# A change to a kernel

A Trainium2 kernel in raw Bass. Each change is traced through the code before it is run; then its result is given, and at the end why.

## The inputs

The reference program's inputs, by name, type and shape:

~~~text
x: float32 [16, 512, 128]
adj: float32 [512, 512]
L0_gnn_Wg0: float32 [128, 128]
L0_gnn_bg0: float32 [128]
L0_gnn_Wg1: float32 [128, 128]
L0_gnn_bg1: float32 [128]
L0_gnn_Wih: float32 [4, 512, 128]
L0_gnn_Whh: float32 [4, 512, 128]
L0_gnn_bih: float32 [4, 512]
L0_gnn_bhh: float32 [4, 512]
L1_gnn_alpha_train: float32 [512]
L1_gnn_w: float32 [128, 128]
L1_gnn_d: float32 [128]
L1_gnn_fc_in_w: float32 [128, 128]
L1_gnn_fc_in_b: float32 [128]
L2_gnn_W1: float32 [128, 128]
L2_gnn_b1: float32 [128]
L2_gnn_W2: float32 [128, 128]
L2_gnn_b2: float32 [128]
L3_gnn_W_lin: float32 [128, 128]
L3_gnn_W_val: float32 [128, 128]
L3_gnn_a: float32 [4, 32]
L3_gnn_W_out: float32 [128, 128]
L3_gnn_src: int32 [256]
L3_gnn_dst: int32 [256]
~~~

## The kernel

This version passes the check below. Parts that the changes do not touch are left out, as marked.

~~~python
from contextlib import ExitStack
import concourse.bass as bass
import numpy as np
from concourse import mybir
F32 = mybir.dt.float32
I32 = mybir.dt.int32
ALU = mybir.AluOpType
ACT = mybir.ActivationFunctionType
AX = mybir.AxisListType
ds = bass.ds
P = 128
N = 512
C = N // P
B = 16
D = 128
# ... lines 16 to 18 left out
    def __init__(self, eng, sem, lag=0):
        self.eng, self.sem, self.lag, self.n = eng, sem, lag, 0
# ... lines 21 to 28 left out
    def wait(self, back=0):
# ... lines 30 to 41 left out
def take(eng, sem, n=1):
    eng.wait_ge(sem, n)
    eng.sem_inc(sem, -n)
def allocators(nc, ctx):
    def sb(name, shape, dt=F32):
        return ctx.enter_context(nc.sbuf_tensor(name, shape, dt))
    def ps(name, shape, dt=F32):
        return ctx.enter_context(nc.psum_tensor(name, shape, dt))
    def sem(name):
        return ctx.enter_context(nc.semaphore(name))
    return sb, ps, sem
def laplacian(nc, k, adj):
    with ExitStack() as ctx:
        sb, ps, sem = allocators(nc, ctx)
# ... lines 56 to 74 left out
        def _(pool):
            link = Link(pool, pool_link)
            link(pool.memset(k.ones[:], 1.0))
            pool.affine_select(out=k.ident[:], in_=k.ones[:], compare_op=ALU.is_equal, fill=0.0, base=0,
# ... lines 79 to 84 left out
        def _(pe):
            pe.wait_ge(adj_loaded, 16)
            pe.wait_ge(consts, 3)
            for c in range(C):
                if c >= 2:
                    pe.wait_ge(turn_used, c - 1)
                for r in range(C):
                    last = pe.transpose(turned[:, c % 2, r * P:(r + 1) * P],
                                        k.adj[:, r, c * P:(c + 1) * P], k.ident[:])
                last.then_inc(turn_ready, 1)
            pe.wait_ge(diag_ready, C)
            for c in range(C):
                last = pe.matmul(dinv_row[:, c * P:(c + 1) * P], k.ones[:], dsel[:, c, :], start=True, stop=True)
# ... lines 98 to 103 left out
        def _(dve):
# ... lines 105 to 109 left out
            for c in range(C):
                link(dve.tensor_tensor(dsel[:, c, :], k.adj[:, c, c * P:(c + 1) * P], k.ident[:], ALU.mult))
# ... lines 112 to 130 left out
            for c in range(C):
                dve.tensor_scalar(dsel[:, c, :], k.ident[:], inv[:, c:c + 1], None, ALU.mult).then_inc(diag_ready, 1)
# ... lines 133 to 139 left out
            for c in range(C):
                here = k.neg[:, c, c * P:(c + 1) * P]
                link(dve.scalar_tensor_tensor(out=here, in0=k.ident[:], scalar=tmp[:, c:c + 1], in1=here,
                                              op0=ALU.mult, op1=ALU.add))
NB = 32
def tridiagonal(nc, k):
    with ExitStack() as ctx:
        sb, ps, sem = allocators(nc, ctx)
# ... lines 148 to 207 left out
        sgn, q, nb, half, tau, tau2, hk, v1, tv1 = (sc[:, i:i + 1] for i in range(9))
# ... lines 209 to 236 left out
        def _(pe):
            def panel(c0, base, steps):
# ... lines 239 to 241 left out
                def norm_sums():
                    take(pe, xx_ready)
                    pe.matmul(totals[:, 0:2], k.ones[:], xx_sum[:], start=True, stop=True).then_inc(sums_ready, 1)
                for _, count, h in steps_of(steps):
                    with pe.Fori(0, count) as _:
# ... lines 247 to 250 left out
                        for c in range(c0, C):
                            last = pe.matmul(pairs(coef, h), xezv[:, 0, c:c + 1].broadcast_to([P, P]), wv(c, h),
# ... lines 253 to 256 left out
                        for c in near:
                            last = pe.matmul(pairs(row_e, h), xezv[:, 1, c:c + 1].broadcast_to([P, P]), wv(c, h),
# ... lines 259 to 268 left out
                        pe.matmul(totals[:, 2:4], k.ones[:], pp_sum[:], start=True, stop=True).then_inc(dot_ready, 1)
                take(pe, grown)
                for i in range(2):
                    for c in range(c0, C):
                        last = pe.transpose(change[:, i, c * P:(c + 1) * P], window(c, i), k.ident[:])
# ... lines 274 to 280 left out
            for c in range(C):
                pe.matmul(change[:, 0, c * P:(c + 1) * P], k.ones[:], first[:, c, 0:P], start=True, stop=True)
            pe.matmul(change[:, 1, 0:P], k.ones[:], first[:, 0, P:2 * P], start=True, stop=True).then_inc(set_up, 1)
        @block.scalar
        def _(act):
            link = Link(act, act_link)
            act.wait_ge(set_up, 5)
            act.nop().then_inc(v_kept, 1)
            def panel(c0, base, steps):
                v = xezv[:, 3, c0:C]
                with act.Fori(0, steps) as j:
                    row = base + j
                    take(act, sums_ready)
                    act.activation(root[:], square, ACT.Sqrt, bias=tiny[:]).then_inc(root_ready, 1)
                    take(act, tau_ready)
                    act.copy(vwv[:, c0:C, ds(j, 1), 0:3:2].rearrange("p c o t -> p c (o t)"),
                             v.unsqueeze(2).broadcast_to([P, C - c0, 2])).then_inc(v_spread, 1)
                    link(act.activation(k.off[:, ds(row, 1)], nb, ACT.Copy, scale=-1.0))
                    link(act.copy(k.tau[:, ds(row, 1)], tau))
                    link(act.copy(k.refl[:, c0:C, ds(row, 1)], v.unsqueeze(2)))
                    act.nop().then_inc(v_kept, 1)
                    link.restart()
                take(act, turned_ready)
                act.copy(wv_t[:, c0 * P:N], change[:, 1, c0 * P:N]).then_inc(sides_ready, 1)
            panels(act, panel)
        @block.vector
        def _(dve):
# ... lines 308 to 312 left out
            def panel(c0, base, steps):
# ... lines 314 to 318 left out
                def scaled(out, h, row):
                    return dve.tensor_tensor(out[:, c0:C, 0:2 * h].rearrange("p c (j t) -> p c j t", t=2),
                                             vwv[:, c0:C, 0:h, 0:2],
                                             pairs(row, h).unsqueeze(1).broadcast_to([P, n, h, 2]), ALU.mult)
                link.start(dve.memset(vwv[:], 0.0))
                link.start(dve.tensor_copy(e, flat(first[:, c0:C, ds(base, 1)])))
                link.start(dve.tensor_tensor(x, flat(A[:, c0:C, ds(base, 1)]), flat(below[:, c0:C, ds(base, 1)]), ALU.mult))
                link(dve.tensor_copy(a_parts[0], a))
                dve.nop().then_inc(grown, 1)
                dve.nop().then_inc(x_ready, 1)
# ... lines 329 to 331 left out
                dve.nop().then_inc(panel_clear, 1)
                link.restart()
                def step(j, h):
                    row = base + j
                    link.start(dve.tensor_tensor(xx[:, :, c0:C], xezv[:, 0:2, c0:C],
                                                 xezv[:, 0:1, c0:C].broadcast_to([P, 2, n]), ALU.mult))
# ... lines 338 to 357 left out
                    link.start(dve.tensor_tensor(half, alpha, nb, ALU.mult))
# ... lines 359 to 361 left out
                    link.start(dve.tensor_scalar(half, half, square, TINY, ALU.add, ALU.max))
# ... lines 363 to 365 left out
                    link.start(dve.reciprocal(tau, half))
# ... lines 367 to 374 left out
                    link.start(dve.tensor_tensor(ae[:, c0:C], flat(A[:, c0:C, ds(row + 1, 1)]), corr[:, c0:C], ALU.subtract))
# ... lines 376 to 382 left out
                    link(dve.tensor_tensor(pp[:, :, c0:C], xezv[:, 2:4, c0:C],
                                           p[:, c0:C].unsqueeze(1).broadcast_to([P, 2, n]), ALU.mult))
                    dve.tensor_reduce(pp_sum[:], pp[:, :, c0:C], AX.X, ALU.add).then_inc(pp_ready, 1)
                    dve.nop().then_inc(tau_ready, 1)
                    link.start(dve.scalar_tensor_tensor(out=tp[:, c0:C], in0=p[:, c0:C], scalar=tau,
                                                        in1=flat(below[:, c0:C, ds(row, 1)]), op0=ALU.mult, op1=ALU.mult))
                    link(dve.tensor_copy(e, flat(first[:, c0:C, ds(row + 1, 1)])))
                    link.start(dve.scalar_tensor_tensor(out=base_x[:, c0:C], in0=tp[:, c0:C], scalar=v1, in1=ae[:, c0:C],
                                                        op0=ALU.mult, op1=ALU.subtract))
                    link(dve.scalar_tensor_tensor(out=tau_v[:, c0:C], in0=v, scalar=tau,
                                                  in1=flat(below[:, c0:C, ds(row + 1, 1)]), op0=ALU.mult, op1=ALU.mult))
                    link.start(dve.tensor_tensor(base_x[:, c0:C], base_x[:, c0:C], flat(below[:, c0:C, ds(row + 1, 1)]),
# ... lines 395 to 402 left out
                    dve.scalar_tensor_tensor(out=vwv[:, c0:C, ds(j, 1), 1:2].rearrange("p c o t -> p (c o t)"), in0=v,
                                             scalar=hk, in1=tp[:, c0:C], op0=ALU.mult, op1=ALU.add).then_inc(grown, 1)
                    link.wait()
                    dve.nop().then_inc(x_ready, 1)
                for start, count, h in steps_of(steps):
                    unroll = 4 if count % 4 == 0 else 2
                    with dve.Fori(0, count // unroll) as j:
                        for u in range(unroll):
                            step(j * unroll + (start + u), h)
# ... lines 412 to 419 left out
            for c in range(C):
                link(dve.tensor_tensor(first[:, c, 0:P], A[:, c, c * P:(c + 1) * P], k.ident[:], ALU.mult))
            link(dve.tensor_scalar(first[:, 0, P:2 * P], k.ident[:], A[:, C - 1, N - 2:N - 1], None, ALU.mult))
            dve.nop().then_inc(set_up, 1)
# ... lines 424 to 430 left out
def eigenvalues(nc, k):
# ... lines 432 to 435 left out
    with ExitStack() as ctx:
        sb, ps, sem = allocators(nc, ctx)
# ... lines 438 to 478 left out
        def _(pool):
            pool.nop().then_inc(poly_free, 2)
# ... lines 481 to 488 left out
        def _(act):
            act.nop().then_inc(prod_free, 2)
# ... lines 491 to 497 left out
        def _(pe):
            pe.nop().then_inc(sign_free, 2)
# ... lines 500 to 513 left out
            for g in range(C):
                for h in range(2):
                    last = pe.matmul(all_passed[:, g:g + 1], passed[:, h, g * P:(g + 1) * P], k.ones[:, 0:1],
# ... lines 517 to 521 left out
        def _(dve):
            link = Link(dve, dve_link)
            dve.memset(zero[:], 0.0).then_inc(set_up, 1)
            dve.tensor_copy(identb[:], k.ident[:]).then_inc(set_up, 1)
# ... lines 526 to 528 left out
            for way, src in ((0, k.off[:, 0:H - 1]), (1, k.off[:, H:N - 1][:, ::-1])):
                link(dve.scalar_tensor_tensor(out=off2[:, way, 1:H], in0=src, scalar=-1.0, in1=src,
# ... lines 531 to 547 left out
            dve.nop().then_inc(total_clear, 1)
# ... lines 549 to 551 left out
            def sweep():
# ... lines 553 to 555 left out
                with dve.Fori(0, H // BLOCK // 4) as i:
                    for turn in range(4):
                        b = turn % 2
                        for s in range(BLOCK):
                            row = i * (4 * BLOCK) + (turn * BLOCK + s)
                            last = s == BLOCK - 1
                            for way in range(2):
                                pair(dve.scalar_tensor_tensor(out=term[:, way, :], in0=flat, scalar=rows[:, way, ds(row, 1)],
# ... lines 564 to 567 left out
                            for way in range(2):
                                pair(dve.scalar_tensor_tensor(out=poly[:, b, way, s + 2, :], in0=poly[:, b, way, s, :],
                                                              scalar=off2[:, way, ds(row, 1)], in1=term[:, way, :],
# ... lines 571 to 576 left out
                        dve.nop().then_inc(poly_full, 1)
                        newest = poly[:, b, :, BLOCK:BLOCK + 2, :]
                        take(dve, poly_free)
                        pair.now(dve.tensor_tensor(poly[:, 1 - b, :, 0:2, :], newest,
                                                   size[:].bitcast(F32).unsqueeze(2).broadcast_to([P, 2, 2, L]), ALU.mult))
# ... lines 582 to 597 left out
                dve.nop().then_inc(total_clear, 1)
# ... lines 599 to 605 left out
            dve.nop().then_inc(passed_ready, 1)
# ... lines 607 to 610 left out
            with dve.Fori(0, ROUNDS) as _:
                link(dve.tensor_scalar(width[:], width[:], 1.0 / (CUTS + 1), None, ALU.mult))
                link(dve.tensor_scalar(steps[:], k.iota[:, 1:CUTS + 1], width[:], None, ALU.mult))
                link(dve.tensor_tensor(cut[:], steps[:].unsqueeze(1).broadcast_to([P, C, CUTS]),
                                       k.lam[:].unsqueeze(2).broadcast_to([P, C, CUTS]), ALU.add))
                link.restart()
                sweep()
                link(dve.tensor_tensor(fewer[:], count[:].rearrange("p (g j) -> p g j", g=C),
                                       need[:].unsqueeze(2).broadcast_to([P, C, CUTS]), ALU.is_ge))
                link(dve.tensor_reduce(moved[:], fewer[:], AX.X, ALU.add))
                link(dve.scalar_tensor_tensor(out=k.lam[:], in0=moved[:], scalar=width[:], in1=k.lam[:],
                                              op0=ALU.mult, op1=ALU.add))
                link.restart()
            link(dve.tensor_scalar(width[:], width[:], 0.5, None, ALU.mult))
            link(dve.tensor_scalar(k.lam[:], k.lam[:], width[:], None, ALU.add))
STEPS = 8
def diffusion_terms(nc, k):
    dt = 1.0 / STEPS
    from math import comb
    with ExitStack() as ctx:
        sb, ps, sem = allocators(nc, ctx)
        half = sb("half", [P, N])
        keep = sb("keep", [P, N])
        scaled = sb("scaled_w", [P, D])
        W = sb("W", [P, D])
        power = sb("power", [P, STEPS + 1, D])
        pi = sb("pi", [P, STEPS + 1, D])
        dcol = sb("dcol", [P, 1])
        S, q, M = k.S, k.M, k.M
        bank = ps("diff_ps", [P, 8, N])
        sig = sem("alpha_sig")
        pe_done = sem("df_pe")
        dve_link = sem("df_dve")
        block = ctx.enter_context(nc.Block())
        ready = [0]
        @block.vector
        def _(dve):
            link = Link(dve, dve_link)
            dve.wait_ge(sig, 1)
            link(dve.tensor_scalar(half[:], half[:], 0.5 * dt, None, ALU.mult))
            link(dve.tensor_tensor(S[:], k.adj_t[:], half[:].unsqueeze(1).broadcast_to([P, C, N]), ALU.mult))
            link(dve.tensor_scalar(keep[:], half[:], -1.0, 1.0 - dt, ALU.mult, ALU.add))
            for c in range(C):
                here = slice(c * P, (c + 1) * P)
                link(dve.tensor_tensor(keep[:, here], keep[:, here], k.ident[:], ALU.mult))
                link(dve.tensor_tensor(S[:, c, here], S[:, c, here], keep[:, here], ALU.add))
            link(dve.tensor_scalar(dcol[:], k.cols[:, 34:35], 0.0, 1.0, ALU.max, ALU.min))
            link(dve.tensor_scalar(scaled[:], k.sq_t[:, 0, :], dcol[:], dt, ALU.mult, ALU.mult))
            link(dve.tensor_copy(power[:, 0, :], k.ident[:]))
            ready.append(link.n)
            dve.wait_ge(pe_done, 1)
            link(dve.tensor_copy(W[:], bank[:, 0, 0:D]))
            link(dve.tensor_copy(power[:, 1, :], W[:]))
            ready.append(link.n)
            for j in range(2, STEPS + 1):
                dve.wait_ge(pe_done, j)
                link(dve.tensor_copy(power[:, j, :], bank[:, j % 2, 0:D]))
                ready.append(link.n)
            for i in range(STEPS + 1):
                link(dve.tensor_scalar(pi[:, i, :], power[:, STEPS - i, :], float(comb(STEPS, i)), None, ALU.mult))
            link(dve.memset(q[:], 0.0))
            for n in range(STEPS):
                for i in range(STEPS - n):
                    link(dve.scalar_tensor_tensor(out=q[:, i, :], in0=power[:, n, :], scalar=dt * comb(n + i, i),
                                                  in1=q[:, i, :], op0=ALU.mult, op1=ALU.add))
            ready.append(link.n)
            dve.wait_ge(pe_done, STEPS + 1)
            for i in range(STEPS + 1):
                link(dve.tensor_tensor(M[:, i, :], bank[:, 2 + i // 4, (i % 4) * D:(i % 4 + 1) * D], q[:, i, :], ALU.add))
                link(dve.tensor_copy(k.r[:, i, :], bank[0:1, 5 + i // 4, (i % 4) * D:(i % 4 + 1) * D]))
            link(dve.tensor_tensor(M[:, 0, :], M[:, 0, :], k.ident[:], ALU.add))
        @block.scalar
        def _(act):
            act.activation(half[:], k.alpha[:], ACT.Sigmoid).then_inc(sig, 1)
        @block.tensor
        def _(pe):
            pe.wait_ge(dve_link, ready[1])
            pe.matmul(bank[:, 0, 0:D], k.sq_t[:, 0, :], scaled[:], start=True, stop=True).then_inc(pe_done, 1)
            for j in range(2, STEPS + 1):
                pe.wait_ge(dve_link, ready[j])
                pe.matmul(bank[:, j % 2, 0:D], W[:], power[:, j - 1, :], start=True, stop=True).then_inc(pe_done, 1)
            pe.wait_ge(dve_link, ready[STEPS + 2])
            for i in range(STEPS + 1):
                pe.matmul(bank[:, 2 + i // 4, (i % 4) * D:(i % 4 + 1) * D], k.w[:, 4, :], pi[:, i, :], start=True, stop=True)
                last = pe.matmul(bank[0:1, 5 + i // 4, (i % 4) * D:(i % 4 + 1) * D], k.cols[:, 33:34], pi[:, i, :],
                                 start=True, stop=True)
            last.then_inc(pe_done, 1)
def vectors_and_diffusion(nc, k):
# ... lines 699 to 704 stand in the diff
        piv = sb("piv", [P, N, 2, C])
        sq = sb("sq", [P, N, 2])
        rec = sb("rec", [P, 2, C])
        gam, mask = k.adj, k.u
        low = sb("low", [P, C])
        norm = sb("norm", [P, C])
        root = sb("vroot", [P, C])
        s = sb("s", [P, 24, C])
        one = sb("one", [P, 16])
        root_ready = sem("vroot_ready")
        norm_ready = sem("norm_ready")
        top_ready = sem("top_ready")
        tops_ready = sem("tops_ready")
        dve_link = sem("vec_dve_link")
        block = ctx.enter_context(nc.Block())
        @block.gpsimd
        def _(pool):
            pool.wait_ge(top_ready, 1)
            pool.partition_all_reduce(one[:, 1:2], one[:, 0:1], P, bass.bass_isa.ReduceOp.max).then_inc(tops_ready, 1)
        @block.tensor
# ... lines 725 to 747 stand in the diff
                step(half, STEPS - 1, 0)
# ... lines 749 to 755 stand in the diff
                for j in range(8):
                    g, nt = half * 2 + j // C, j % C
# ... lines 758 to 764 stand in the diff
                with act.Fori(0, (STEPS - 2) // 2 - half) as _:
                    evacuate(half, 0)
                    evacuate(half, 1)
                if half:
                    evacuate(half, 0)
                    act.wait_ge(norm_ready, 1)
                    act.activation(root[:], norm[:], ACT.Sqrt).then_inc(root_ready, 1)
                    evacuate(half, 1)
                evacuate(half, None)
        @block.vector
        def _(dve):
            link = Link(dve, dve_link)
            link(dve.tensor_tensor(k.work[:, 0:N], k.off[:], k.off[:], ALU.mult))
            link(dve.tensor_scalar(k.work[:, 0:N], k.work[:, 0:N], 1e-36, -1.0, ALU.max, ALU.mult))
            link(dve.memset(sq[:], 0.0))
            link(dve.tensor_copy(sq[:, 1:N, 0], k.work[:, 0:N - 1]))
            link(dve.tensor_copy(sq[:, 1:N, 1], k.work[:, 0:N - 1][:, ::-1]))
            lam_all = k.lam[:].unsqueeze(1).broadcast_to([P, N, C])
            link(dve.tensor_tensor(piv[:, :, 0, :], k.diag[:].unsqueeze(2).broadcast_to([P, N, C]), lam_all, ALU.subtract))
            link(dve.tensor_tensor(piv[:, :, 1, :], k.diag[:, ::-1].unsqueeze(2).broadcast_to([P, N, C]), lam_all,
                                   ALU.subtract))
            link.restart()
            per = 7
            pair = Link(dve, dve_link, lag=1)
            with dve.Fori(0, (N - 1) // per) as i:
                for j in range(per):
                    def pivots(way, shift):
                        return piv[:, ds(i * per + (j + shift), 1), way, :].rearrange("p o g -> p (o g)")
                    for way in range(2):
                        pair(dve.reciprocal(rec[:, way, :], pivots(way, 0)))
                    for way in range(2):
                        pair(dve.scalar_tensor_tensor(out=pivots(way, 1), in0=rec[:, way, :],
                                                      scalar=sq[:, ds(i * per + (j + 1), 1), way], in1=pivots(way, 1),
                                                      op0=ALU.mult, op1=ALU.add))
                pair.flush()
                pair.restart()
            top = piv[:, :, 0, :].rearrange("p k g -> p g k")
            bottom = piv[:, ::-1, 1, :].rearrange("p k g -> p g k")
            diag = k.diag[:].unsqueeze(1).broadcast_to([P, C, N])
            offs = k.off[:].unsqueeze(1).broadcast_to([P, C, N])
            link(dve.tensor_tensor(gam[:], top, bottom, ALU.add))
            link(dve.tensor_tensor(gam[:], gam[:], diag, ALU.subtract))
            for g in range(C):
                link(dve.tensor_scalar(gam[:, g, :], gam[:, g, :], k.lam[:, g:g + 1], None, ALU.add))
            link(magnitude(dve, gam[:], gam[:]))
            link(dve.tensor_reduce(low[:], gam[:], AX.X, ALU.min))
            for g in range(C):
                link(dve.tensor_scalar(mask[:, g, :], gam[:, g, :], low[:, g:g + 1], None, ALU.is_le))
            both = piv[:].rearrange("p k t g -> p (k t g)")
            link(dve.tensor_scalar(gam[:].rearrange("p g k -> p (g k)"), both[:, 0:C * N], 0.0, TINY, ALU.is_equal, ALU.mult))
            link(dve.tensor_tensor(both[:, 0:C * N], both[:, 0:C * N], gam[:].rearrange("p g k -> p (g k)"), ALU.add))
            link(dve.tensor_scalar(gam[:].rearrange("p g k -> p (g k)"), both[:, C * N:], 0.0, TINY, ALU.is_equal, ALU.mult))
            link(dve.tensor_tensor(both[:, C * N:], both[:, C * N:], gam[:].rearrange("p g k -> p (g k)"), ALU.add))
            link(dve.reciprocal(both, both))
            up, down = top, bottom
            link(dve.scalar_tensor_tensor(out=up, in0=top, scalar=-1.0, in1=offs, op0=ALU.mult, op1=ALU.mult))
            link(dve.memset(down[:, :, 0:1], 0.0))
            link(dve.scalar_tensor_tensor(out=down[:, :, 1:N], in0=bottom[:, :, 1:N], scalar=-1.0,
                                          in1=k.off[:, 0:N - 1].unsqueeze(1).broadcast_to([P, C, N - 1]),
                                          op0=ALU.mult, op1=ALU.mult))
            for g in range(C):
                link(dve.tensor_tensor_scan(gam[:, g, ::-1], up[:, g, ::-1], mask[:, g, ::-1], 0.0, ALU.mult, ALU.add))
                link(dve.tensor_tensor_scan(k.vec[:, g, :], down[:, g, :], mask[:, g, :], 0.0, ALU.mult, ALU.add))
            link(dve.tensor_tensor(k.vec[:], k.vec[:], gam[:], ALU.add))
            link(dve.tensor_tensor(k.vec[:], k.vec[:], mask[:], ALU.subtract))
            link(dve.tensor_tensor(gam[:], k.vec[:], k.vec[:], ALU.mult))
            dve.tensor_reduce(norm[:], gam[:], AX.X, ALU.add).then_inc(norm_ready, 1)
            dve.tensor_copy(one[:, 0:1], k.lam[:, C - 1:C]).then_inc(top_ready, 1)
            dve.wait_ge(root_ready, 1)
            link(dve.reciprocal(norm[:], root[:]))
            dve.wait_ge(tops_ready, 1)
            tol, se, ae = one[:, 2:3], one[:, 3:4], one[:, 4:5]
            link(dve.tensor_scalar(tol, one[:, 1:2], 1.0, 8.0 * 2.0 ** -24, ALU.add, ALU.mult))
            a, b, c, d, big, want, sign, c128, c384, t1, t2 = (s[:, j, :] for j in range(11))
            def join(m, c):
                link(dve.tensor_scalar(se, k.off[:, m - 1:m], 0.0, 2.0, ALU.is_ge, ALU.mult))
                link(dve.tensor_scalar(se, se, -1.0, None, ALU.add))
                link(dve.tensor_tensor(ae, se, k.off[:, m - 1:m], ALU.mult))
                link(dve.tensor_tensor(a, k.vec[:, :, m - 1], norm[:], ALU.mult))
                link(dve.tensor_tensor(b, k.vec[:, :, m], norm[:], ALU.mult))
# ... lines 845 to 884 left out
def back_transform(nc, k):
    LEVELS = 7
    with ExitStack() as ctx:
        sb, ps, sem = allocators(nc, ctx)
# ... lines 889 to 903 left out
        def _(pool):
            pool.affine_select(out=upper[:], in_=k.ones[:], compare_op=ALU.is_gt, fill=0.0, base=0,
                               pattern=[[1, P]], channel_multiplier=-1).then_inc(consts, 1)
        @block.tensor
        def _(pe):
# ... lines 909 to 913 left out
            for c in range(C):
                for g in range(C):
                    last = pe.transpose(area[:, c, g * P:(g + 1) * P], k.vec[:, g, c * P:(c + 1) * P], k.ident[:])
# ... lines 917 to 922 left out
            for b in range(C):
                last = pe.transpose(area[:, b, 0:P], pw[:, 1, b, :], k.ident[:])
# ... lines 925 to 934 left out
            for b in range(C):
                for c in range(C):
                    last = pe.transpose(area[:, b, c * P:(c + 1) * P], k.refl[:, c, b * P:(b + 1) * P], k.ident[:])
# ... lines 938 to 947 left out
            for i in range(C):
                for c in range(C):
                    last = pe.transpose(area[:, i, c * P:(c + 1) * P], k.u[:, c, i * P:(i + 1) * P], k.ident[:])
            mine(last)
        @block.vector
        def _(dve):
# ... lines 954 to 960 left out
            for c in range(C):
                chain(dve.tensor_tensor(junk[:, c, :], k.tau[:, c * P:(c + 1) * P], k.ident[:], ALU.mult))
# ... lines 963 to 975 left out
            for b in range(C):
                chain(dve.tensor_tensor(inv[:, b, :], pw[:, 0, b, :], k.ident[:], ALU.add))
# ... lines 978 to 1003 left out
def load(nc, k, ins):
    with ExitStack() as ctx:
        sb, ps, sem = allocators(nc, ctx)
# ... lines 1007 to 1034 left out
        def _(pool):
# ... lines 1036 to 1042 left out
            pool.dma_start(k.alpha[:], ins["L1_gnn_alpha_train"].rearrange("(o n) -> o n", o=1)
                           .broadcast_to([P, N])).then_inc(vec, 16)
            for i, name in enumerate(("L3_gnn_src", "L3_gnn_dst")):
                pool.dma_start(k.edge_row[:, i, :], ins[name].rearrange("(o e) -> o e", o=1)
                               .broadcast_to([P, E])).then_inc(vec, 16)
            pool.wait_ge(vec, 16 * 12)
            pool.nop().then_inc(pool_link, 1)
        @block.tensor
        def _(pe):
            pe.wait_ge(loaded, 16 * 11)
            pe.wait_ge(pool_link, 1)
            for j, src in enumerate((wih, whh)):
                if j:
                    pe.wait_ge(used, 1)
                for s in range(4):
                    for g in range(4):
                        last = pe.transpose(area[:, s, g * P:(g + 1) * P], src[:, s * 4 + g, :], k.ident[:])
                last.then_inc(turned, 1)
            pe.wait_ge(used, 2)
            for i in range(4):
                pe.transpose(area[:, 0, i * P:(i + 1) * P], square[:, i, :], k.ident[:])
            pe.transpose(area[:, 1, 0:36], stack[0:36, :], k.ident[0:36, 0:36]).then_inc(turned, 1)
# ... lines 1065 to 1075 left out
def graph_conv(nc, k):
    with ExitStack() as ctx:
        sb, ps, sem = allocators(nc, ctx)
# ... lines 1079 to 1083 left out
        bank = [ps(f"gc{i}", [P, 2, N]) for i in range(4)]
# ... lines 1085 to 1088 left out
        def _(pe):
            for c in range(C):
                last = pe.matmul(bank[3][0:1, 1, :], k.ones[:, 0:1], k.adj_t[:, c, :], start=(c == 0), stop=(c == C - 1))
            last.then_inc(ready[3], 1)
            for i in range(B + 3):
# ... lines 1094 to 1108 left out
                if 0 <= b < B:
# ... lines 1110 to 1112 left out
                    pe.matmul(bank[2][:, b % 2, :], k.ones[0:1, :], bias4[:], start=True, stop=False)
# ... lines 1114 to 1159 left out
def lstms(nc, k):
    with ExitStack() as ctx:
        sb, ps, sem = allocators(nc, ctx)
# ... lines 1163 to 1167 left out
        bank = ps("gate_ps", [P, 2, 4, N])
# ... lines 1169 to 1178 left out
        def windows(s, nb, nw, i, slot, t):
            return k.h[:, ds(i * (2 * nb) + slot * nb, nb), t:t + s * (nw - 1) + 1:s]
        @block.tensor
        def _(pe):
            for s, nb, nw in plan:
# ... lines 1184 to 1202 left out
                for slot in range(2):
                    take(pe, state_ready[slot])
                    pe.nop().then_inc(state_ready[slot], 1)
        @block.scalar
        def _(act):
            for slot in range(2):
                act.nop().then_inc(gates_read[slot], 1)
            for s, nb, nw in plan:
                w = (s - 1) * 4
                n = nb * nw
                with act.Fori(0, B // nb // 2) as _:
                    for t in range(s):
                        for slot in range(2):
                            take(act, gates_ready[slot])
                            gates = [g for g in range(4) if t or g != 1]
                            for g in gates:
                                last = act.activation(gate[:, slot, g, 0:n], bank[:, slot, g, 0:n], FUNCS[g],
                                                      bias=k.gate_bias[:, w + g:w + g + 1])
# ... lines 1221 to 1228 left out
        def _(dve):
            link = Link(dve, dve_link)
            for slot in range(2):
                dve.nop().then_inc(state_ready[slot], 1)
# ... lines 1233 to 1256 left out
def add_turned(nc, k):
    with ExitStack() as ctx:
        _, ps, sem = allocators(nc, ctx)
        bank = ps("turn_back", [P, 4, N])
# ... lines 1261 to 1264 left out
        def _(pe):
            for b in range(B):
                if b >= 4:
                    pe.wait_ge(used, b - 3)
                for c in range(C):
                    last = pe.transpose(bank[:, b % 4, c * P:(c + 1) * P], k.h[:, b, c * P:(c + 1) * P], k.ident[:])
# ... lines 1271 to 1278 left out
def layer_norm(nc, k, tag, out=None):
    R = C * B
    with ExitStack() as ctx:
        sb, _, sem = allocators(nc, ctx)
# ... lines 1283 to 1301 left out
        def _(dve):
            link = Link(dve, dve_link)
            per = lambda t, c: t[:, c * B:(c + 1) * B]
            for c in range(C):
                link(dve.tensor_reduce(per(mean, c), k.x[:, c], AX.X, ALU.add))
                link(dve.tensor_scalar(per(mean, c), per(mean, c), 1.0 / D, None, ALU.mult))
                dve.tensor_tensor(k.x[:, c], k.x[:, c], per(mean, c).unsqueeze(2).broadcast_to([P, B, D]),
# ... lines 1309 to 1315 left out
            for c in range(C):
                link(dve.tensor_tensor(k.x[:, c], k.x[:, c], per(root, c).unsqueeze(2).broadcast_to([P, B, D]),
                                       ALU.mult))
        @block.sync
        def _(sp):
            if out is not None:
# ... lines 1322 to 1325 left out
def turn_x(nc, k):
    with ExitStack() as ctx:
        _, ps, sem = allocators(nc, ctx)
        bank = ps("turn_x", [P, 4, N])
# ... lines 1330 to 1334 left out
        def _(pe):
            for b in range(B):
                if b >= 4:
                    pe.wait_ge((used_dve, used_act)[b % 2], (b - 4) // 2 + 1)
                for c in range(C):
                    last = pe.transpose(bank[:, b % 4, c * P:(c + 1) * P], k.x[:, c, b, :], k.ident[:])
# ... lines 1341 to 1347 left out
        def _(act):
            for b in range(1, B, 2):
                act.wait_ge(ready, b + 1)
                act.copy(k.h[:, b, :], bank[:, b % 4, :]).then_inc(used_act, 1)
def spectral(nc, k):
    with ExitStack() as ctx:
        sb, ps, sem = allocators(nc, ctx)
# ... lines 1355 to 1358 left out
        bank = [ps(f"sp{i}", [P, 2, N]) for i in range(4)]
# ... lines 1360 to 1364 left out
        def _(pe):
            for i in range(B + 2):
# ... lines 1367 to 1381 left out
                if 0 <= b < B:
# ... lines 1383 to 1387 left out
                    pe.matmul(bank[2][:, b % 2, :], k.ones[0:1, :], bias4[:], start=True, stop=False)
# ... lines 1389 to 1392 left out
            for j in range(16):
                g, nt = j // C, j % C
# ... lines 1395 to 1397 left out
                for c in range(C):
                    last = pe.matmul(bank[3][:, j % 2, :], k.u_t[:, c, nt * P:(nt + 1) * P],
# ... lines 1400 to 1403 left out
        def _(dve):
# ... lines 1405 to 1417 left out
            for j in range(16):
                g, nt = j // C, j % C
                dve.wait_ge(ready[3], j + 1)
                to = k.x[:, nt, g * 4:g * 4 + 4, :]
# ... lines 1422 to 1424 left out
        def _(act):
            for b in range(B):
# ... lines 1427 to 1429 left out
                act.activation(hid[:, b % 2, :], bank[1][:, b % 2, :], ACT.Relu, bias=k.cols[:, 32:33])\
# ... lines 1431 to 1434 left out
def attention(nc, k):
    DH = D // HEADS
    with ExitStack() as ctx:
        sb, ps, sem = allocators(nc, ctx)
# ... lines 1439 to 1474 left out
        def _(pe):
# ... lines 1476 to 1492 left out
            for c in range(C):
                last = pe.matmul(area[:, 3, 0:E], k.ones[:], gath[:, c, :], start=(c == 0), stop=(c == C - 1))
# ... lines 1495 to 1570 left out
        def _(dve):
# ... lines 1572 to 1579 left out
            for i in range(2):
                for f in range(EC):
                    link(dve.tensor_tensor(junk[:], edge[:, i, f * P:(f + 1) * P], k.ident[:], ALU.mult))
# ... lines 1583 to 1590 left out
            for h in range(HEADS):
                here = slice(h * DH, (h + 1) * DH)
                link(dve.tensor_copy(a_cols[here, h:h + 1], k.cols[here, 35:36]))
            for h in range(HEADS):
                link(dve.tensor_scalar(a_wide[:, h, :], k.ones[:], a_cols[:, h:h + 1], None, ALU.mult))
# ... lines 1596 to 1603 left out
            dve.nop().then_inc(to_act, 1)
            dve.wait_ge(act_done, 1)
            for f in range(EC):
                link(dve.tensor_tensor(junk[:], log_row[:, f * P:(f + 1) * P], k.ident[:], ALU.mult))
                link(dve.tensor_reduce(log_col[:, f:f + 1], junk[:], AX.X, ALU.add))
            link(dve.tensor_scalar(mask[:], same[:], 1.0, 1e30, ALU.subtract, ALU.mult))
            link(dve.tensor_tensor(mask[:], mask[:], log_row[:].unsqueeze(1).broadcast_to([P, EC, E]), ALU.add))
# ... lines 1611 to 1644 left out
            dve.nop().then_inc(to_act, 1)
# ... lines 1646 to 1651 left out
            for f in range(EC):
                v = val[:, f, :, :].rearrange("p b (h x) -> p (b h) x", x=DH)
                link(dve.tensor_tensor(v, v, score[:, f, :, :].rearrange("p b h -> p (b h)").unsqueeze(2)
                                       .broadcast_to([P, B * HEADS, DH]), ALU.mult))
# ... lines 1656 to 1671 left out
def build(nc, ins, out):
    with ExitStack() as ctx:
        sb, _, sem = allocators(nc, ctx)
        k = Kept()
        k.ones = sb("ones", [P, P])
        k.ident = sb("ident", [P, P])
# ... lines 1678 to 1692 left out
        with ExitStack() as spectrum:
# ... lines 1694 to 1716 left out
            with ExitStack() as terms:
                sb, _, _ = allocators(nc, terms)
                k.S = sb("S", [P, C, N])
                k.M = sb("M", [P, STEPS + 1, D])
                k.r = sb("r", [1, STEPS + 1, D])
# ... lines 1722 to 1744 left out
~~~

## The check

Each version is built for the chip and then run in the instruction-level simulator with its race detector on. The run must end, and the outputs must be finite and agree with the reference within bounds. A version can fail by a data race, a semaphore race, a deadlock, NaN or inf, wrong values, a read of memory that it has not written, or a refusal by the build. The simulator fills memory that was never written with NaN and refuses most reads of bytes that still belong to an earlier tile.

## Change 1, to the kernel above

~~~diff
--- before.py
+++ after.py
@@ -699,6 +699,7 @@
     with ExitStack() as ctx:
         sb, ps, sem = allocators(nc, ctx)
         acc = sb("horner", [P, 2, C, 8, D])
+        bias = sb("horner_bias", [P, 2, C, D])
         bank = ps("horner_ps", [P, 8, N])
         full = sem("horner_full")
         free = sem("horner_free")
@@ -725,23 +726,34 @@
         def _(pe):
             def rows_of(half, j):
                 return half * 2 + j // C, j % C
-            def step(half, i, src):
+            for i in range(STEPS, -1, -1):
+                take(pe, free, C)
+                for nt in range(C):
+                    here = bank[:, nt, 0:D]
+                    last = pe.matmul(here, k.ones[0:1, :], k.r[:, i, :], start=True, stop=(i == STEPS))
+                    if i < STEPS:
+                        for c in range(C):
+                            last = pe.matmul(here, k.S[:, c, nt * P:(nt + 1) * P], bias[:, (i + 1) % 2, c, :],
+                                             start=False, stop=(c == C - 1))
+                    last.then_inc(full, 1)
+            def step(half, i, src, last_step=False):
                 for j in range(8):
                     g, nt = rows_of(half, j)
                     if nt == 0:
                         take(pe, free, C)
                     here = bank[:, j, :]
-                    pe.matmul(here.rearrange("p (b d) -> p b d", d=D), k.ones[0:1, :],
-                              k.r[:, ds(i, 1), :].broadcast_to([1, 4, D]), start=True, stop=False)
+                    if src is not None:
+                        for c in range(C):
+                            pe.matmul(here, k.S[:, c, nt * P:(nt + 1) * P],
+                                      acc[:, src, c, j // C * 4:j // C * 4 + 4, :].rearrange("p b d -> p (b d)"),
+                                      start=(c == 0), stop=False)
+                    if last_step:
+                        pe.matmul(here.rearrange("p (b d) -> p b d", d=D), k.ident[:],
+                                  bias[:, 0, nt:nt + 1, :].broadcast_to([P, 4, D]), start=False, stop=False)
                     for b in range(4):
                         last = pe.matmul(here[:, b * D:(b + 1) * D], k.h[:, g * 4 + b, nt * P:(nt + 1) * P],
                                          k.M[:, ds(i, 1), :].rearrange("p i d -> p (i d)"),
-                                         start=False, stop=(src is None and b == 3))
-                    if src is not None:
-                        for c in range(C):
-                            last = pe.matmul(here, k.S[:, c, nt * P:(nt + 1) * P],
-                                             acc[:, src, c, j // C * 4:j // C * 4 + 4, :].rearrange("p b d -> p (b d)"),
-                                             start=False, stop=(c == C - 1))
+                                         start=(src is None), stop=(src is None or b == 3))
                     last.then_inc(full, 1)
             for half in range(2):
                 step(half, STEPS, None)
@@ -749,7 +761,7 @@
                 with pe.Fori(0, (STEPS - 2) // 2) as n:
                     step(half, n * -2 + (STEPS - 2), 1)
                     step(half, n * -2 + (STEPS - 3), 0)
-                step(half, 0, 1)
+                step(half, 0, 1, last_step=True)
         @block.scalar
         def _(act):
             def evacuate(half, to):
@@ -758,7 +770,12 @@
                     take(act, full)
                     there = k.x[:, nt, g * 4:g * 4 + 4, :] if to is None else acc[:, to, nt, j // C * 4:j // C * 4 + 4, :]
                     act.copy(there, bank[:, j, :].rearrange("p (b d) -> p b d", d=D)).then_inc(free, 1)
-            act.nop().then_inc(free, 2 * C)
+            act.nop().then_inc(free, C)
+            for i in range(STEPS, -1, -1):
+                for nt in range(C):
+                    take(act, full)
+                    act.copy(bias[:, i % 2, nt, :], bank[:, nt, 0:D]).then_inc(free, 1)
+            act.nop().then_inc(free, C)
             for half in range(2):
                 evacuate(half, 0)
                 evacuate(half, 1)
~~~

### Trace

1. Hunks in order.
 - A new SBUF tensor `bias` [128, 2, 4, 128] fp32 is added, 4096 bytes per partition.
 - PE gains nine rounds, i = 8 to 0. They use banks 0 to 3 (columns 0:128), `k.r`, `k.S`, `bias`, `free` and `full`.
 - `step` drops the `k.r` matmul, puts the `k.S` matmuls first, gains an identity matmul under `last_step`, and changes its start and stop flags.
 - The last call passes `last_step=True`.
 - ACT's opening `free` increment goes from 8 to 4. ACT then gains nine rounds of four copies into `bias`, and then a nop that adds 4 to `free`.

2. Is the algebra preserved? Before, A_i = S·A_{i+1} + H·M_i + 1·r_i. Now the r part runs alone: b_i = S·b_{i+1} + 1·r_i, with b_8 = 1·r_8. The batch part omits r. The recurrence is linear, so A_0 is the batch part plus b_0. `last_step` adds `bias[:, 0, nt:nt+1, :]`, and i = 0 was stored at slot `i % 2` = 0. The identity as stationary operand returns the moving operand unchanged. Each of the four batch entries of group `g` gets the same row block `nt`. The values agree.

3. Operand shapes. `k.ones[0:1, :]` with `k.r[:, i, :]` contracts over one partition and gives [128, 128]. `k.S[:, c, nt*P...]` with `bias[:, (i+1)%2, c, :]` contracts over 128 and gives [128, 128]. The identity matmul moves [128, 4, 128], 512 columns in one bank. ACT reads PSUM and writes fp32 SBUF. All are legal.

4. Start flags in `step`. With `src is None`, four matmuls each start and stop on columns b*128 to b*128+127 of one bank. Each start clears the bank's bits but not its data, and no later matmul accumulates there in that group, so each quarter keeps its product. With `src` set, c = 0 starts over all 512 columns, c = 1 to 3 accumulate, the identity accumulates, and the four `k.h` matmuls add into their quarters. On the chip `stop` at b = 3 matters little, since the Trainium skill's PSUM page gives `last_mm` no observable effect. In the bias rounds, i = 8 is start and stop; i = 7 starts with r and then adds four products. Columns 128 to 511 are not read there.

5. Bias rounds by hand. ACT's first nop makes `free` 4. PE at i = 8 takes 4, leaving 0, writes banks 0 to 3 and raises `full` once for each. ACT takes `full` four times, copies banks 0 to 3 into slot 0, and each copy adds 1 to `free`. PE at i = 7 needs 4, which only those four copies supply. Slot 0 is therefore complete before PE reads `bias[:, 0, c, :]`. Middle trip, i = 4: PE reads slot 1, written at i = 5, after four completions. Last trip, i = 0: PE reads slot 1 from i = 1, and ACT writes slot 0.

6. Can ACT overwrite a slot PE still reads? Round i = 6 writes slot 0, which PE read in round 7. ACT's copy waits on `full` from PE's first round-6 group. The TensorE page says matmuls complete in program order, so the round-7 reads are over. Closed by `last.then_inc(full, 1)`.

7. The boundary into `step(0, 8, None)`. After PE's take at i = 0, `free` is 0. The ACT stream there is: take `full`, copy bank 0, +1; take, copy bank 1, +1; take, copy bank 2, +1; take, copy bank 3, +1; then `act.nop().then_inc(free, C)`. Is that nop held until the bank 3 copy has completed? No line between the copy and the nop waits for it. The PSUM page calls a nop a sequencer instruction whose increment can fire while an earlier engine instruction is still in flight, because the sequencer waits only for dispatch. So `free` can go to 3 + 4 = 7 while copy 3 still reads `bank[:, 3, 0:D]`.

8. What does PE do with it? `take(pe, free, C)` at j = 0 waits for 4. It can be met by the nop's 4 with none, some or all of the copies. The take is meant to mean that banks 0 to 3 have been evacuated. PE then writes banks 0, 1, 2 and 3 with no further wait until j = 4. Bank 3 comes after twelve matmuls, so a real overlap is unlikely in time, yet no semaphore orders the write after copy 3's read. The same wait can be satisfied by two different sets of increments.

9. Could something else order it? PE's j = 0 to 3 groups read `k.h` and `k.M` and wait only on `free`. `full` was raised before copy 3 started, so it says nothing about the copy's end. The old code put its single nop of 8 before any ACT copy, where there was nothing to overtake. Printed code elsewhere places a wait ahead of such nops, as in `link.wait()` before `dve.nop().then_inc(x_ready, 1)`. The new nop has none.

10. Later counts. If everything lands, `free` is 8 at step 0. Takes at j = 0 and j = 4 leave 0 plus returned copies. At step s the j = 0 take implies that the first four copies of step s−1 are done, which `acc` group 0 needs; j = 4 implies the other four. This matches the former totals, so there is no deadlock. `full` stays balanced, at 36 increments and 36 takes in the bias rounds.

11. Is b_0 visible at `last_step`? By then many later ACT copies have completed and their increments have been taken. ACT's queue is strict FIFO, and the read comes far later. The slot is never rewritten, so half 1 reads it as well.

12. Other items. `k.S`, `k.M` and `k.r` are written in `diffusion_terms`, an earlier block. DVE in this block writes `k.work`, `k.adj`, `k.u` and `k.vec`, none of which the bias rounds touch. The 4 KiB of new SBUF sits in a context whose total cannot be formed, since the allocations in `build` are left out.

13. Weighing. The algebra, flags, slots and counts hold. The weak place is the second `act.nop().then_inc(free, C)`, which lets PE's first batch take pass on increments unordered with the last bias copy. The ambiguous wait at j = 0 is met before the possible bank 3 overlap, so a semaphore race ranks above a data race. A pass remains possible if the detector treats ACT's nop as ordered behind its copies. A space refusal is a small residual. The forecast is a semaphore race on `free`.

Verdict before the run: it fails with a semaphore race (chance of passing: 42 in 100).

### Result

The version failed with a semaphore race.

~~~text
SemaphoreRace: PE (I-9542) waits for semaphore $186 horner_free >= 4, which can be met by Activation (I-10324) (incremented it to 1), Activation (I-10327) (incremented it to 2), Activation (I-10330) (incremented it to 3), Activation (I-10333) (incremented it to 4) and also by Activation (I-10334) (incremented it to 8): on hardware the wait may pass after either.
~~~

## Trying a fix

Steps 7 and 8 found it: I-9542 is the first batch take, I-10324 to I-10333 the last bias copies, I-10334 the unordered nop. The first eight-bank step alone needs that credit, so that step should skip its second take; waiting on `free` in ACT could miss PE's decrement.

~~~diff
--- before.py
+++ after.py
@@ -740,5 +740,5 @@
                 for j in range(8):
                     g, nt = rows_of(half, j)
-                    if nt == 0:
+                    if nt == 0 and (j == 0 or half or src is not None):
                         take(pe, free, C)
                     here = bank[:, j, :]
@@ -776,5 +776,4 @@
                     take(act, full)
                     act.copy(bias[:, i % 2, nt, :], bank[:, nt, 0:D]).then_inc(free, 1)
-            act.nop().then_inc(free, C)
             for half in range(2):
                 evacuate(half, 0)
~~~

The first batch take can now be met only by the four last bias copies. Banks 4 to 7 have no earlier use in this block, so their first writes need no credit. That step takes 4 and its copies return 8, so the later totals are as before and `half` 1 still takes twice. A hidden fault in the values or the accumulation flags is the remaining risk, and a small one. Chance of passing: 88 in 100.

The patched version passed the check.

The pass bears out the cause and cures the fault: the unordered increment is gone, and the copies' own increments admit the first batch step. Banks 4 to 7 start without a take, as the forecast argued. No part of the change and no overlap is given up, and the printed lines show no other place to mend. The two hunks ran only together, so neither is proven alone; the patched version was not run on a chip.

## Why change 1 failed

The rule comes from the message, which objects to a wait that different increments can meet. An increment that the wait did not count is safe when it is ordered after the wait or after the increments that were counted; the nop was ordered after neither, and its 4 alone could meet the wait. Before the change, the single `act.nop().then_inc(free, 2 * C)` came ahead of any ACT copy and had nothing to overtake.

By the PSUM page's account of a nop a chip is exposed too: PE could write a bank that ACT still reads, giving a collision or wrong data. An overlap at bank 3 may be rare, but the nop waits for the completion of none of the four copies, so banks 0 to 2 are not protected either; not run.

The trace in hindsight. The forecast was right. Steps 7 and 8 decided it, though step 8 judges the timing for bank 3 alone while it grants that none of the four copies need have landed. The result settles step 13's doubt whether the checker orders ACT's nop behind its copies: it does not. The possible bank 3 overlap was not reported; in the patched version the first batch take needs all four bias copies, so that overlap is closed. Step 12's space total rested on left-out allocations; the patched version keeps `bias` and builds. Its pass also agrees with the algebra, flags and slots of steps 2, 4 and 5.

To carry over. When a change adds increments to a semaphore that a later wait counts, by a trailing nop or by any other instruction, check whether that wait can be met by them instead of by the completions that the wait stands for. They are safe if they are ordered after the wait or after those completions.
